# A change to a kernel

A Trainium2 kernel in raw Bass. Each change is traced through the code before it is run; then its result is given, and at the end why.

## The kernel

This version passes the check below. Parts that the changes do not touch are left out, as marked.

~~~python
from contextlib import ExitStack
from dataclasses import dataclass
from typing import Callable
import numpy as np
import concourse.bass as bass
from concourse import mybir
ALU = mybir.AluOpType
ACT = mybir.ActivationFunctionType
AX = mybir.AxisListType
F32 = mybir.dt.float32
F32R = mybir.dt.float32r
BF16 = mybir.dt.bfloat16
I32 = mybir.dt.int32
B, S, D = 32, 128, 128
H, HD = 16, 8
G = 2
NG = B // G
GT = G * S
# ... lines 19 to 21 left out
PARTS = 3
WINDOWS = ((0, PARTS), (1, PARTS), (2, PARTS))
ROWS = sum(hi - lo for lo, hi in WINDOWS) * HD
HALVES = 2
HH = H // HALVES
BASE = 64
# ... lines 28 to 31 left out
class At:
    STEPS = G * RING
    def __init__(self, reg, k):
        self.reg, self.k = reg, k
# ... lines 36 to 49 left out
    def has(self, lo, hi):
        return self.reg is not None or lo <= self.k <= hi
# ... lines 52 to 58 left out
class Semaphores:
    def __init__(self, nc):
        self.nc, self.made, self.kept = nc, [], []
# ... lines 62 to 75 left out
    def clear(self):
        with self.nc.Block() as block:
            @block.gpsimd
            def _(pool):
# ... lines 80 to 82 left out
class Stage:
    def __init__(self, semaphores, name):
        self.semaphores, self.name = semaphores, name
    def __call__(self, label):
        self.semaphores.made.append(self.semaphores.nc.alloc_semaphore(f"{self.name}_{label}"))
        return self.semaphores.made[-1]
    def keep(self, label):
        self.semaphores.kept.append(self.semaphores.nc.alloc_semaphore(f"{self.name}_{label}"))
# ... lines 91 to 98 left out
                emit(At(i, k))
        k = loop_to
    for k in range(k, last + 1):
        emit(At(None, k))
def joined_steps(engine, lead, lead_emit, emit, first, loops, last, handed=None, ask=0):
    def lead_step(t):
        if handed is not None and t.reg is None and t.k == lead.join - ask:
            engine.wait_ge(handed, 1)
        lead_emit(t)
    if lead is None:
        steps(engine, emit, first, loops, last)
        return
    steps(engine, lead_step, lead.begun, lead.loops, lead.join - 1)
    offset = lead.join - first
    for k in range(lead.join, lead.last + 1):
        lead_step(At(None, k))
        emit(At(None, k - offset))
    steps(engine, emit, lead.last + 1 - offset, loops, last)
@dataclass
class Program:
    sp: Callable
    pool: Callable
    dve: Callable
    act: Callable
    pe: Callable
class Ahead:
    def __init__(self):
        self.lead = None
    def steps(self):
        return range(self.lead.first, self.lead.begun)
# ... lines 129 to 141 stand in the diff
        return self.sources(self.splits[self.LATE:])
# ... lines 143 to 149 stand in the diff
            engine.dma_start(staging, source).then_inc(loaded, 16)
    def spread_bias(self, engine, by_rel_stored):
        source, by_rel_dram, _ = self.by_rel
        copies = KVH * S // D
        engine.dma_start(by_rel_dram.ap().rearrange("h (p i) r -> (h p) i r", i=copies), source[:].unsqueeze(1).to_broadcast([D, copies, RELS])).then_inc(by_rel_stored, 16)
    def load_bias(self, sp, by_rel_stored, bias_loaded):
        _, by_rel_dram, bias = self.by_rel
        sp.wait_ge(by_rel_stored, 16)
        for h in range(KVH):
            sp.dma_start(bias[:, h % 2, h // 2, :], bass.AP(by_rel_dram, h * S * RELS + S - 1, [[RELS - 1, S], [1, S]])).then_inc(bias_loaded, 16)
        sp.wait_ge(bias_loaded, 16 * KVH)
    def take_hi(self, nc, act, i, early_loaded, late_loaded, hi_made):
        if i == 0:
            act.wait_ge(early_loaded, 16 * len(self.early()))
        if i == self.n_early():
            act.wait_ge(late_loaded, 16 * len(self.late()))
        whole, hi, _ = self.split_pieces()[i]
        nc.scalar.copy(hi, whole).then_inc(hi_made, 1)
    def take_lo(self, nc, pool, i, hi_made, lo_made):
        whole, hi, lo = self.split_pieces()[i]
        pool.wait_ge(hi_made, i + 1)
        nc.gpsimd.tensor_tensor(lo, whole, hi.bitcast(F32), ALU.subtract).then_inc(lo_made, 1)
    def fold(self, nc, pool, i, folds_loaded, fold_step):
        staging, _, halves, total, factor = self.folds[i]
        if i == 0:
            pool.wait_ge(folds_loaded, 16 * len(self.sources(self.folds)))
        else:
            pool.wait_ge(fold_step, 3 * i)
        nc.gpsimd.tensor_tensor(halves[:], staging[:, 0:2], staging[:, 2:4], ALU.add).then_inc(fold_step, 1)
        pool.wait_ge(fold_step, 3 * i + 1)
# ... lines 180 to 182 left out
class Norm:
    SLOTS = 8
    def __init__(self, nc, ctx):
        def sb(label, shape):
            return ctx.enter_context(nc.sbuf_tensor(label, shape, F32))
        self.stats = sb("norm_stats", [S, self.SLOTS, 6])
        self.moments = sb("norm_moments", [S, self.SLOTS, 2])
        self.var_eps = sb("norm_var_eps", [S, self.SLOTS])
        self.eps = sb("norm_eps", [S, self.SLOTS])
        self.minus_half = sb("norm_minus_half", [S, self.SLOTS])
        self.one = sb("norm_one", [S, self.SLOTS])
        self.mean = sb("norm_mean", [S, B])
        self.rstd = sb("norm_rstd", [S, B])
# ... lines 196 to 218 left out
class Opening:
    PIECES = (0, 4, 8, 16, 24, 32)
    def __init__(self, nc, sem, ctx, a, x_sb, norm, ident, identb, by_rel):
        def sb(label, shape, dt=F32):
            return ctx.enter_context(nc.sbuf_tensor(f"load_{label}", shape, dt))
        self.a, self.x_sb, self.norm, self.ident, self.identb, self.by_rel = a, x_sb, norm, ident, identb, by_rel
        self.table = sb("table", [BUCKETS, REP, D])
        self.table_halves = sb("table_halves", [BUCKETS, 2, D])
        self.table_mean = sb("table_mean", [BUCKETS, D])
        self.buckets = sb("buckets", [BUCKETS, RELS])
        self.ones = sb("ones", [SHIFT, HH, GT], BF16)
        self.stats, self.moments, self.var_eps = sb("stats", [S, B, 6]), sb("moments", [S, B, 2]), sb("var_eps", [S, B])
        self.ident_step, self.stats_taken, self.moments_ready = sem("ident_step"), sem("stats_taken"), sem("moments_ready")
        self.var_ready, self.rstd_ready = sem("var_ready"), sem("rstd_ready")
        self.table_loaded, self.fold_step, self.rel_made, self.rel_ready = sem("table_loaded"), sem("fold_step"), sem("rel_made"), sem("rel_ready")
        self.ones_ready, self.ones_placed = sem("ones_ready"), sem("ones_placed")
        self.x_loaded = [sem(f"x_loaded{i}") for i in range(len(self.PIECES) - 1)]
    def batches(self, i):
        return range(self.PIECES[i], self.PIECES[i + 1])
    def piece_of(self, batch):
        return next(i for i in range(len(self.PIECES) - 1) if batch in self.batches(i))
# ... lines 240 to 246 left out
    def place_ones(self, engine, QK):
        engine.wait_ge(self.ones_ready, 1)
        for p in range(RING):
            for half in range(HALVES):
                at = half * BASE + ROWS
                engine.dma_start(QK[p][at:at + SHIFT, 1], self.ones[:]).then_inc(self.ones_placed, 16)
# ... lines 253 to 284 left out
    def keep_table(self, nc, act, ps_rel):
        act.wait_ge(self.rel_made, 1)
        nc.scalar.copy(self.by_rel[:], ps_rel).then_inc(self.rel_ready, 1)
def head_attention(nc, sem, name, x_sb, norm, ident, identb, QK, layers, mask, scale, prepare, opening, make_lead, staging, make_follow, handed):
    with ExitStack() as ctx:
        tiles = ExitStack()
        def sb(label, shape, dt=F32):
            return tiles.enter_context(nc.sbuf_tensor(f"{name}_{label}", shape, dt))
        def psum(label, shape, dt=F32):
            return tiles.enter_context(nc.psum_tensor(f"{name}_{label}", shape, dt))
# ... lines 295 to 301 left out
        NL = len(layers)
        NB_ALL, NG_ALL = NL * B, NL * NG
        kv_src = [source for _, source in layers]
        wq, wk, wv, wo = ([sb(f"w{c}{i}", [D, D]) for i in range(NL)] for c in "qkvo")
        bq, bk, bv = ([sb(f"b{c}{i}", [D, 1]) for i in range(NL)] for c in "qkv")
        bo = [sb(f"bo{i}", [S, D]) for i in range(NL)]
# ... lines 308 to 321 left out
        qk_dram = [nc.dram_tensor(f"{name}_qk_parts{p}", (2, PARTS, D, GT), BF16) for p in range(RING)]
# ... lines 323 to 335 left out
        loaded, qk_loaded = [sem(f"loaded{i}") for i in range(NL)], [sem(f"qk_loaded{i}") for i in range(NL)]
# ... lines 337 to 339 left out
        prep_early, prep_late, prep_folds = sem("prep_early"), sem("prep_late"), sem("prep_folds")
        prep_hi, prep_lo, prep_fold = sem("prep_hi"), sem("prep_lo"), sem("prep_fold")
# ... lines 342 to 346 left out
        q_made = sem("q_made")
        qk_made = sem("qk_made")
        qk_ready = sem("qk_ready")
        v_made = sem("v_made")
        v_ready = sem("v_ready")
        split_step = sem("split_step")
        qk_stored = [sem.keep(f"qk_stored{p}") for p in range(2)]
        qk_placed = [sem(f"qk_placed{p}") for p in range(RING)]
        max_scored = sem("max_scored")
        max_taken = sem("max_taken")
        shift_hi = sem("shift_hi")
        shiftT_made = sem("shiftT_made")
        shiftT_ready = sem("shiftT_ready")
        shift_placed = [sem(f"shift_placed{p}") for p in range(2)]
        exp_scored = sem("exp_scored")
        exp_done = sem("exp_done")
        pv_done = sem("pv_done")
        spread_ready = sem("spread_ready")
        spread_turned = sem("spread_turned")
        recip_ready = sem("recip_ready")
        o_ready = sem("o_ready")
        oT_made = sem("oT_made")
        oT_ready = sem("oT_ready")
        y_made = sem("y_made")
        x_biased = sem("x_biased")
        x_done = sem("x_done")
        stats_taken = sem("stats_taken")
        LOADS = 4 + 3 * masked
        N_SPLIT = 4 + masked
        SPLITS = N_SPLIT + 4
# ... lines 377 to 389 stand in the diff
            engine.wait_ge(x_done, NB_ALL)
        tiles.close()
        staging.close()
        follow = make_follow(ctx, normed, over, opening and opening.stats[:].rearrange("s b c -> s (b c)"))
        def slot(t, ahead=0):
            return (t.k // G + ahead) % RING
        def layer_of(t, group):
            return min((t.k // G + group) // NG, NL - 1)
        def layer_at(t, batch):
            return min((t.k + batch) // B, NL - 1)
        def kv_of(t, group):
            return xnT if kv_src[layer_of(t, group)] is None else kvT
        def rows_of(half, n):
            return slice(half * BASE, half * BASE + n)
        def heads_of(v):
            return slice(v * HU, (v + 1) * HU)
        def q_turn(t):
            first = t.reg is None and t.k // G == -FA
            return t.k % 2 == (1 if first and lead is not None else 0) and t.has(-2 * FA, 2 * NG_ALL - 2 - 2 * FA)
        def v_heads(tile):
            return tile[:, :, SLOT:SLOT + H * TILE].rearrange("s j (h d) -> s j h d", d=TILE)
        def load_qk_weights(engine, i):
            w = layers[i][0]
            for dst, src in ((wq, w["q"]), (wk, w["k"]), (bq, w["bq"]), (bk, w["bk"])):
                engine.dma_start(dst[i][:], src).then_inc(qk_loaded[i], 16)
        def load_vo_weights(engine, i):
            w = layers[i][0]
            for dst, src in ((wv, w["v"]), (wo, w["o"]), (bv, w["bv"]), (bo, w["bo"])):
                engine.dma_start(dst[i][:], src).then_inc(loaded[i], 16)
        def sp_program(sp):
            if kv_src[0] is not None:
                sp.dma_start(kvT[0][:], kv_src[0][:, 0:GT]).then_inc(kv_loaded[0], 16)
            if opening is not None:
                for i in range(len(Opening.PIECES) - 1):
                    opening.load_x(sp, i)
                opening.place_ones(sp, QK)
            for i in range(0 if opening is None else 1, NL):
# ... lines 427 to 434 left out
            if lead is not None:
                prepare.load(sp, 0, 1, prepare.early(), prep_early)
            follow.sp_start(sp)
            def emit(t):
                if t.has(-2 * LA, 2 * NG_ALL - 1 - 2 * LA):
                    p, half = slot(t, LA), t.k % 2
                    if half == 0:
                        if opening is not None and t.k == -2 * LA:
                            sp.wait_ge(opening.ones_placed, 16 * HALVES * RING)
                        sp.wait_ge(qk_stored[p % 2], t.pair(16, LA, 1))
                        apart(sp, t, turns_sp)
                        need(sp, exp_scored, t.batch(PAIRS))
                        apart(sp, t, turns_sp)
                    row = 0
                    for lo, hi in WINDOWS:
                        n = (hi - lo) * HD
                        source = bass.AP(qk_dram[p], half * HH * GT, [[H * GT, n], [(PARTS + lo) * D * GT, 2], [1, HH * GT]])
                        sp.dma_start(QK[p][half * BASE + row:half * BASE + row + n].rearrange("r c h t -> r c (h t)"), source).then_inc(qk_placed[p], 16)
                        row += n
                if t.has(1 - MA, NB_ALL - MA):
                    p, j = (t.k + MA - 1) // G % RING, (t.k + MA - 1) % G
                    turned = shiftT[(t.k + MA - 1) % 2]
                    sp.wait_ge(shiftT_ready, t.batch(1, MA))
                    apart(sp, t, turns_sp)
                    for i in range(SHIFT):
                        at = ROWS + i
                        sp.dma_start(QK[p][at:at + BASE + 1:BASE, 0, :, j * S:j * S + S], turned[:, i, :]).then_inc(shift_placed[(t.k + MA - 1) % 2], 16)
                to = layer_of(t, FA + 1)
                if kv_src[to] is not None and t.k % 2 == 0 and t.has(-2 * FA, 2 * NG_ALL - 4 - 2 * FA):
                    p = slot(t, FA + 1)
                    need(sp, v_made, t.group(1, FA + 2 - RING))
                    apart(sp, t, turns_sp)
                    need(sp, qk_made, t.group(1, FA + 2 - RING))
                    apart(sp, t, turns_sp)
# ... lines 469 to 475 stand in the diff
                if t.reg is None and 0 <= t.k - CLEAR < CLEARS and follow.sp_clear is not None:
                    follow.sp_clear(sp, t.k - CLEAR)
                if t.reg is None and t.k == NB_ALL - 2 and follow.sp_tables is not None:
                    follow.sp_tables(sp)
            steps(sp, emit, FIRST, LOOPS, LAST)
            follow.sp(sp)
        def pool_program(pool):
            pool.sem_inc(rstd_ready, norm.SLOTS // G)
            if opening is not None:
                opening.make_ident(nc, pool)
            for p in range(RING):
                nc.gpsimd.memset(V[p][:], 0.0).then_inc(v_zeroed, 1)
                if p == 1 and opening is not None:
                    opening.finish(nc, pool, 0)
            pool.wait_ge(v_zeroed, RING)
            for p in range(RING):
                nc.gpsimd.memset(v_heads(V[p])[:, :, :, HD:HD + 1], 1.0).then_inc(v_filled, 1)
            if opening is not None:
                opening.finish(nc, pool, 1)
                opening.finish(nc, pool, 2)
            def split(t):
                a = 0
                made = parts[slot(t, FA) % 2]
                need(pool, qk_stored[slot(t, FA) % 2], t.pair(16, FA))
                apart(pool, t, turns_pool)
                for c in range(2):
                    pool.wait_ge(qk_ready, t.group(2, FA * 2 + c + 1))
                    apart(pool, t, turns_pool)
                    full = qk_full[:, c, :]
                    hi, mid, lo = (made[:, c, r if c == 0 else PARTS - 1 - r] for r in range(PARTS))
# ... lines 506 to 509 left out
                        pool.wait_ge(split_step, t.group(SPLITS, FA * SPLITS + a))
                        apart(pool, t, turns_pool)
                    if masked and c == 0:
                        did(nc.gpsimd.tensor_tensor(qm[:].rearrange("f (j q) -> f j q", j=G), full.rearrange("f (j q) -> f j q", j=G),
                                                    any_all[:].unsqueeze(1).to_broadcast([D, G, S]), ALU.mult))
                        full = qm[:]
                    did(nc.gpsimd.tensor_scalar(hi, full, 1.0, 0.0, ALU.mult, ALU.add))
                    did(nc.gpsimd.tensor_tensor(rest[:], full, hi, ALU.subtract))
                    did(nc.gpsimd.tensor_scalar(mid, rest[:], 1.0, 0.0, ALU.mult, ALU.add))
                    did(nc.gpsimd.tensor_tensor(lo, rest[:], mid, ALU.subtract))
                p = slot(t, FA)
                need(pool, qk_placed[p], t.turn(96, 0, 2 * FA))
                apart(pool, t, turns_pool)
                pool.dma_start(qk_dram[p].ap().rearrange("c r f t -> f (c r) t"), made[:].rearrange("f c r t -> f (c r) t")).then_inc(qk_stored[p % 2], 16)
            def emit(t):
                even = t.k % 2 == 0
                if masked and t.reg is None and t.k == FIRST:
                    pool.wait_ge(mask_step, 8)
                if not even and t.has(1 - 2 * FA, 2 * NG_ALL - 1 - 2 * FA):
                    split(t)
                    of = layer_of(t, FA)
                    if t.k == 2 * (of * NG - FA) + 1:
                        pool.wait_ge(loaded[of], 16 * LOADS)
                    pool.wait_ge(xn_ready, t.group(1, FA + 1))
                    xg = x_sb[:, bass.ds(t.group(G, (FA - of * NG) * G), G), :]
                    nc.gpsimd.tensor_tensor(xg, xg, bo[of][:].unsqueeze(1).to_broadcast([S, G, D]), ALU.add).then_inc(x_biased, 1)
                if opening is not None and t.reg is None and t.k in OPEN_POOL:
                    opening.finish(nc, pool, OPEN_POOL[t.k])
                if even and t.has(4, NB_ALL + 2):
                    pool.wait_ge(moments_ready, t.group(1, -1))
# ... lines 540 to 550 stand in the diff
                if t.reg is None:
                    for j in FRONTS.get(t.k, ()):
                        follow.pool_front(pool, Turn(None, j))
            joined_steps(pool, lead, lead and lead.pool, emit, FIRST, LOOPS, LAST)
            follow.pool(pool)
        def dve_program(dve):
            if opening is not None:
                norm.constants(nc)
                nc.vector.memset(opening.ones[:], 1.0).then_inc(opening.ones_ready, 1)
                opening.take_stats(nc, dve, 0)
                opening.take_stats(nc, dve, 1)
            def read_masks():
                nc.vector.memset(ones[:], 1.0).then_inc(mask_step, 1)
                dve.wait_ge(loaded[0], 16 * LOADS)
                nc.vector.tensor_scalar(keep[:], mask_in[:], 0.0, None, ALU.not_equal).then_inc(mask_step, 1)
                dve.wait_ge(mask_step, 2)
                nc.vector.tensor_reduce(row_any[:], keep[:, 0, :], AX.X, ALU.max).then_inc(mask_step, 1)
            def make_drops():
                dve.wait_ge(mask_step, 4)
                nc.vector.tensor_scalar(any_all[:], ps_xv[:, 0, 0:S], 1.0, None, ALU.min).then_inc(mask_step, 1)
                dve.wait_ge(mask_step, 5)
                nc.vector.tensor_scalar(keep[:], keep[:], -1.0, 1e30, ALU.add, ALU.mult).then_inc(mask_step, 1)
                dve.wait_ge(mask_step, 6)
                nc.vector.tensor_scalar(drop_q[:], keep[:, 0, :], row_any[:, 0:1], None, ALU.mult).then_inc(mask_step, 1)
                nc.vector.tensor_tensor(drop_k[:], keep[:, 1, :], any_all[:], ALU.mult).then_inc(mask_step, 1)
                dve.wait_ge(mask_step, 8)
            def normalise(t):
                need(dve, xnT_made, t.group(1, FA + 1))
                if layer_of(t, FA + 1) > 0:
                    dve.wait_ge(rstd_ready, t.group(1, FA + 2 - NG + norm.SLOTS // G))
# ... lines 581 to 588 left out
            def maxima(t, v):
                if t.has(-MA, NB_ALL - MA - 1):
# ... lines 591 to 595 left out
            def emit(t):
# ... lines 597 to 600 left out
                if t.has(3, NB_ALL + 2):
# ... lines 602 to 604 left out
                if t.has(1 - MA, NB_ALL - MA):
# ... lines 606 to 610 left out
                if not odd and t.has(4, NB_ALL + 2):
# ... lines 612 to 619 left out
                if t.has(1, NB_ALL):
# ... lines 621 to 626 left out
                if t.has(2, NB_ALL + 1):
# ... lines 628 to 635 left out
                if t.reg is None:
                    for j in FRONTS.get(t.k, ()):
                        follow.dve_front(dve, Turn(None, j))
                    if t.k == NB_ALL - 1:
                        follow.dve_logits(dve)
                    if t.k == NB_ALL:
                        follow.dve_choose(dve)
                    if t.k == NB_ALL + 1:
# ... lines 644 to 650 left out
        def act_program(act):
# ... lines 652 to 659 left out
            def emit(t):
                now, nxt, prev = t.has(0, NB_ALL - 1), t.has(1 - MA, NB_ALL - MA), t.has(1, NB_ALL)
# ... lines 662 to 669 left out
                if t.has(2, NB_ALL + 1):
# ... lines 671 to 675 left out
                    nc.scalar.activation(oT[:], ps_out[:, 0, :], ACT.Identity, bias=bv[of][:, 0:1]).then_inc(oT_ready, 1)
# ... lines 677 to 680 left out
                if t.reg is None and t.k == NB_ALL:
                    follow.act_route(act)
                if front:
                    act.wait_ge(xnT_made, t.group(1, FA + 1))
                    need(act, qk_made, t.group(1, FA + 1 - RING))
                    need(act, v_made, t.group(1, FA + 1 - RING))
                    nc.scalar.copy(xnT[slot(t, FA)][:], ps_xv[:, 0, :]).then_inc(xnT_ready, 1)
                if now:
                    exponents(t, 1)
                if q_turn(t):
                    if t.k // G == layer_of(t, FA) * NG - FA:
                        act.wait_ge(qk_loaded[layer_of(t, FA)], 64)
                    act.wait_ge(q_made, t.group(1, FA + 1))
                    need(act, split_step, t.group(SPLITS, (FA - 1) * SPLITS + N_SPLIT))
                    nc.scalar.activation(qk_full[:, 0, :], ps_qk[:, 0, :], ACT.Identity, bias=bq[layer_of(t, FA)][:, 0:1]).then_inc(qk_ready, 1)
                if t.k % 2 == 1 and t.has(1 - 2 * FA, 2 * NG_ALL - 1 - 2 * FA):
                    act.wait_ge(qk_made, t.group(1, FA + 1))
                    need(act, split_step, t.group(SPLITS, FA * SPLITS))
                    nc.scalar.activation(qk_full[:, 1, :], ps_qk[:, 1, :], ACT.Identity, bias=bk[layer_of(t, FA)][:, 0:1]).then_inc(qk_ready, 1)
                if t.k % 2 == 1 and t.has(1 - 2 * VA, 2 * NG_ALL - 1 - 2 * VA):
                    if t.k == 1 - 2 * VA:
                        act.wait_ge(v_filled, RING)
                    act.wait_ge(v_made, t.group(1, VA + 1))
                    need(act, pv_done, t.group(PAIRS * G, 0))
                    nc.scalar.copy(v_heads(V[slot(t, VA)])[:, :, :, 0:HD], ps_xv[:, 1, :].rearrange("s (j h d) -> s j h d", j=G, d=HD)).then_inc(v_ready, 1)
                if lead is None and t.reg is None and BULK[0] <= t.k < BULK[1]:
                    prepare.load(act, t.k - BULK[0], BULK[1] - BULK[0], prepare.early(), prep_early)
                if opening is not None and t.reg is None and t.k == LAST - 8:
                    act.wait_ge(opening.rel_ready, 1)
                    prepare.spread_bias(act, by_rel_stored)
                if t.reg is None and WORK <= t.k < WORK + 16 and prepare.folds:
                    prepare.load(act, t.k - WORK, 16, prepare.sources(prepare.folds), prep_folds)
# ... lines 713 to 725 stand in the diff
                    for j in FRONTS.get(t.k, ()):
                        follow.act_front(act, Turn(None, j))
            joined_steps(act, lead, lead and lead.act, emit, FIRST, LOOPS, LAST, handed)
            follow.act(act)
        def pe_program(pe):
            if opening is not None:
                pe.wait_ge(opening.ident_step, 3)
            def count_masks():
                pe.wait_ge(mask_step, 3)
                nc.tensor.matmul(ps_xv[:, 0, 0:S], ones[:], keep[:, 1, :], start=True, stop=True).then_inc(mask_step, 1)
            def take_banks(t):
                if t.k == FIRST:
                    pe.wait_ge(lead.qk_ready, 2 * NG - 2)
                if t.k == 1 - 2 * FA:
                    pe.wait_ge(lead.qk_ready, 2 * NG)
                if t.k == -MA:
                    pe.wait_ge(lead.biased, B)
                if t.k == 0:
                    pe.wait_ge(lead.pT_ready, B)
                    pe.wait_ge(lead.v_ready, NG)
                    pe.wait_ge(lead.o_ready, B)
                if t.k == 1:
                    pe.wait_ge(lead.x_done, B)
            def scores(t, v):
                with_max, with_exp = t.has(-MA, NB_ALL - MA - 1), t.has(0, NB_ALL - 1)
                q_of, e_of = (t.k + MA) // G % RING, slot(t)
                max_of, exp_of = (slice(j * S, (j + 1) * S) for j in ((t.k + MA) % G, t.k % G))
                if with_max:
                    if v == 0:
                        pe.wait_ge(qk_placed[q_of], t.turn(96, 1, MA))
# ... lines 756 to 803 left out
            def project_q(t):
# ... lines 805 to 809 left out
                if t.has(1 - MA, NB_ALL - MA):
                    pe.wait_ge(shiftT_ready, t.batch(1, MA))
                nc.tensor.matmul(ps_qk[:, 0, :], wq[of][:], xnT[p][:], start=True, stop=True).then_inc(q_made, 1)
            def project_k(t):
# ... lines 814 to 817 left out
                if t.has(1 - MA, NB_ALL - MA):
# ... lines 819 to 849 left out
            def emit(t):
                even = t.k % 2 == 0
                now, nxt, prev = t.has(0, NB_ALL - 1), t.has(1 - MA, NB_ALL - MA), t.has(1, NB_ALL)
# ... lines 853 to 864 left out
                if t.has(2, NB_ALL + 1):
# ... lines 866 to 873 left out
                if t.has(2, NB_ALL + 1):
# ... lines 875 to 883 left out
                if t.reg is None:
                    if t.k == NB_ALL - 3:
                        pe.wait_ge(max_taken, PAIRS * NB_ALL)
# ... lines 887 to 896 left out
KVH, WD = 4, 64
FEAT = KVH * WD
REP = H // KVH
RELS = 2 * S
# ... lines 901 to 921 left out
def shared_heads(nc, sem, name, x_sb, norm, ident, folded, bias, ctx, bank_scores, bank_pT_v, bank_o, bank_xy, bank_k, bank_q):
    def sb(label, shape, dt=F32, side="left"):
        return ctx.enter_context(nc.sbuf_tensor(f"{name}_{label}", shape, dt, side=side))
# ... lines 925 to 970 left out
    def dve_step(t):
# ... lines 972 to 982 left out
        if t.has(-AHEAD, B - 1 - AHEAD):
# ... lines 984 to 986 left out
            nc.vector.tensor_tensor(scores[p][:], ps_scores[:, :, 0:2 * S].rearrange("q r (j k) -> q r j k", j=2), bias[:], ALU.add).then_inc(biased, 1)
# ... lines 988 to 1008 left out
    def act_step(t):
# ... lines 1010 to 1020 left out
        if t.has(-2, B - 3):
            act.wait_ge(max_ready, t.batch(1, 3))
            need(act, probs_ready, t.batch(1, 2))
            for s in range(KVH):
                last = nc.scalar.activation(E[:, s, :], scores[t.k % 2][:, s // 2, s % 2, :], ACT.Exp, bias=neg_max[t.k % 2][:, s:s + 1], accum_out=sums[:, s:s + 1])
# ... lines 1026 to 1120 left out
CHUNKS = (
    [(None, True)] * 2 + [(e, True) for e in range(EXP) for _ in range(2)],
# ... lines 1123 to 1156 left out
def experts(nc, sem, name, x_sb, norm, ident, QK, w, small, matrices, layer, out, ctx, normed, over):
# ... lines 1158 to 1161 left out
    n_up = sum(up for _, up in chunks)
# ... lines 1163 to 1166 left out
    def sb(label, shape, dt=F32, stack=ctx):
        return stack.enter_context(nc.sbuf_tensor(f"{name}_{label}", shape, dt))
# ... lines 1169 to 1196 left out
    def psum(label, shape):
        return ctx.enter_context(nc.psum_tensor(f"{name}_{label}", shape, F32))
# ... lines 1199 to 1243 left out
    def before(of, c):
        return sum(x <= c for x in of)
# ... lines 1246 to 1353 left out
    def route_find(dve, h, choice):
        these = half_of(h, B)
        source, top = (probs, others)[choice][:, these], best[:, choice, these]
        did(nc.vector.tensor_reduce(top, source, AX.X, ALU.max))
        did(nc.vector.tensor_tensor(hit[:, these], source, per_token(top), ALU.is_equal))
# ... lines 1359 to 1393 left out
    def dve_rest(dve):
# ... lines 1395 to 1434 left out
        def take_lo(t, c, group=0):
            if c in lo_by_dve:
                b = buffer(t, c, group)
                dve.wait_ge(hi_ready, t.batch(C, group * C + c + 1))
                need(dve, down_done, t.batch(C, group * C + c + 1 - HB))
                nc.vector.tensor_tensor(hidden_lo[b][:], hidden[b][:], hidden_hi[b][:].bitcast(F32), ALU.subtract).then_inc(lo_dve, 1)
        def emit(t):
            now, prev = t.has(0, NMG - 1), t.has(1, NMG)
            for c in range(C):
                if now:
                    make_hidden(t, c)
                if now and c > 0:
                    take_lo(t, c - 1)
                if prev and c == 0:
                    take_lo(t, C - 1, -1)
# ... lines 1450 to 1494 left out
    def act_rest(act):
# ... lines 1496 to 1502 left out
        def take_hi(t, c, group=0):
            b = buffer(t, c, group)
            act.wait_ge(hidden_ready, t.batch(C, group * C + c + 1))
            need(act, down_done, t.batch(C, group * C + c + 1 - HB))
            nc.scalar.copy(hidden_hi[b][:], hidden[b][:]).then_inc(hi_ready, 1)
# ... lines 1508 to 1513 left out
        def emit(t):
            now, prev = t.has(0, NMG - 1), t.has(1, NMG)
            for c in range(C):
                if now and not (t.reg is None and t.k == 0 and c < AHEAD):
                    squash(t, c)
                if now and c > 0:
                    take_hi(t, c - 1)
                if prev and c == 0:
                    take_hi(t, C - 1, -1)
# ... lines 1523 to 1551 left out
    def pe_rest(pe):
        over(pe)
        pe.sem_inc(y_turned, 1)
        def three(out, hi, lo, rhs_hi, rhs_lo, start, stop):
            nc.tensor.matmul(out, hi, rhs_hi, start=start, stop=False, skip_group_check=True)
            nc.tensor.matmul(out, lo, rhs_hi, start=False, stop=False, skip_group_check=True)
            return nc.tensor.matmul(out, hi, rhs_lo, start=False, stop=stop, skip_group_check=True)
# ... lines 1559 to 1624 left out
def sparse_experts(nc, sem, name, x_sb, norm, ident, QK, w, small, matrices, ctx, normed, over, blank, ahead):
    def sb(label, shape, dt=F32, stack=ctx):
        return stack.enter_context(nc.sbuf_tensor(f"{name}_{label}", shape, dt))
    def psum(label, shape):
        return ctx.enter_context(nc.psum_tensor(f"{name}_{label}", shape, F32))
# ... lines 1630 to 1641 left out
    before, ones = sb("before", [S, S], BF16), sb("ones", [S, S], BF16)
# ... lines 1643 to 1683 left out
    scattered = [[sem.keep(f"scattered{h}_{choice}") for choice in range(2)] for h in range(2)]
# ... lines 1685 to 1827 left out
    def route_find(dve, h, choice):
        these = half(h, B)
        source, top = (probs, others)[choice][:, these], best[:, choice, these]
        if choice == 0:
            dve.wait_ge(squashed, 2 * h + 2)
        did(nc.vector.tensor_reduce(top, source, AX.X, ALU.max))
        did(nc.vector.tensor_tensor(hit[:, these], source, per_token(top), ALU.is_equal))
# ... lines 1835 to 1887 left out
    def dve_rest(dve):
# ... lines 1889 to 1894 left out
        def take_lo(u):
            dve.wait_ge(hi_ready, u + 1)
            need(dve, last_done, u - 2)
            nc.vector.tensor_tensor(hT_lo[u % 3][:], ps_hT[:, u % 2, 0:F], hT_hi[u % 3][:].bitcast(F32), ALU.subtract).then_inc(lo_ready, 1)
# ... lines 1899 to 1919 left out
        for u in range(FIRST, LAST + 1):
# ... lines 1921 to 1924 left out
            if exists(u + TURN_H):
                take_lo(u + TURN_H)
# ... lines 1927 to 1977 left out
    def act_rest(act):
# ... lines 1979 to 1983 left out
        def take_hi(u):
            act.wait_ge(hT_made, u + 1)
            need(act, last_done, u - 2)
            nc.scalar.copy(hT_hi[u % 3][:], ps_hT[:, u % 2, 0:F]).then_inc(hi_ready, 1)
# ... lines 1988 to 1998 left out
        for u in range(FIRST, LAST + 1):
            if exists(u + LAG):
                squash(u + LAG)
            if exists(u + TURN_H):
                take_hi(u + TURN_H)
# ... lines 2004 to 2011 left out
            for front, at in enumerate(LEAD_FRONT):
                if u - at in (2, 4, 6):
                    ahead.lead.act_early(front, (u - at) // 2 - 1)
# ... lines 2015 to 2037 left out
    def pe_rest(pe):
# ... lines 2039 to 2065 left out
        def last_products(u):
# ... lines 2067 to 2071 left out
            for c in range(2):
                at = bass.ds(expert[u] * 2 + c, 1) if routed(u) else slice(c, c + 1)
                both = down[:, at].rearrange("f a p d -> f (a p d)")
# ... lines 2075 to 2095 left out
        for u in range(FIRST, LAST + 1):
# ... lines 2097 to 2111 left out
            for front, at in enumerate(LEAD_FRONT):
                if u - at in (1, 3, 5):
                    ahead.lead.pe_early(front, (u - at) // 2)
# ... lines 2115 to 2120 left out
def decoder(nc, a, out):
    scale = HD ** -0.5
    with ExitStack() as ctx:
        def sb(stack, label, shape, dt=F32):
            return stack.enter_context(nc.sbuf_tensor(label, shape, dt))
# ... lines 2126 to 2128 left out
        bias = sb(ctx, "bias", [S, 2, 2, S])
# ... lines 2130 to 2132 left out
        def heads(sem, name, layers, mask, prepare, opening, make_lead, staging, make_follow):
            names = ("q", "k", "v", "o", "bq", "bk", "bv", "bo")
            return head_attention(nc, sem, name, x_sb, norm, ident, identb, QK, [({c: a[f"{layer}_{c}"] for c in names}, kv) for layer, kv in layers],
                           mask, scale, prepare, opening, make_lead, staging, make_follow, None if make_lead is None else handed)
        def counts(layer):
            n = len(CHUNKS[layer])
            return {"gate": n, "up": sum(up for _, up in CHUNKS[layer]), "down": n}
        def matrices(stack, layer):
            if layer == 0:
                n = (EXP + 1) * 2
                return [*(sb(stack, f"experts0_gate_up_{part}", [128, 2 * n, 128], F32R) for part in ("hi", "lo")), sb(stack, "experts0_down", [128, n, 2, 128], F32R)]
            return [sb(stack, f"experts{layer}_{kind}_{part}", [128, n, 128], F32R)
                    for kind, n in counts(layer).items() for part in ("hi", "lo")]
        def splits(staging, layer, made):
            whole = [sb(staging, f"experts{layer}_whole{i}", [128, len(CHUNKS[layer]), 128]) for i in range(Prepare.LATE)]
            if layer == 0:
                gate_up_hi, gate_up_lo, down = made
                n = (EXP + 1) * 2
                first, second = slice(0, n), slice(n, 2 * n)
                return [(whole[0], a["experts0_gate_up"][:, first], gate_up_hi[:, first], gate_up_lo[:, first]),
                        (whole[1], a["experts0_gate_up"][:, second], gate_up_hi[:, second], gate_up_lo[:, second]),
                        (whole[0], a["experts0_down"], down[:, :, 0, :], down[:, :, 1, :])]
            return [(whole[i % Prepare.LATE][:, 0:n], a[f"experts{layer}_{kind}"], *made[2 * i:2 * i + 2])
                    for i, (kind, n) in enumerate(counts(layer).items())]
        def router_tiles(stack, layer):
            return [sb(stack, f"experts{layer}_{c}", [D, n]) for c, n in (("router", SLOTS), ("router_bias", SLOTS), ("rank", EXP))]
        def mixture(sem, layer, small, made):
            name = f"experts{layer}"
            def follow(stack, normed, over, blank):
                w = {c: a[f"{name}_{c}"] for c in ("router", "router_bias", "rank")}
                if layer == 0:
                    w["tables"] = a[f"{name}_tables"]
                    return sparse_experts(nc, sem, name, x_sb, norm, ident, QK, w, small, made, stack, normed, over, blank, ahead)
                return experts(nc, sem, name, x_sb, norm, ident, QK, w, small, made, layer, out, stack, normed, over)
            return follow
        with ExitStack() as shared:
            folded = [sb(shared, f"shared1_{c}", [D, FEAT]) for c in "qkvo"]
            with ExitStack() as first:
                made = matrices(first, 0)
                small = router_tiles(first, 0)
                with ExitStack() as staging:
                    by_rel = sb(staging, "by_rel", [D, RELS])
                    by_rel_dram = nc.dram_tensor("by_rel_dram", (KVH, S, RELS), F32)
                    to_split = splits(staging, 0, made)
                    halves = sb(staging, "halves", [D, 2, FEAT])
                    folds = [(sb(staging, f"shared1_{c}_whole", [D, REP, FEAT]), a[f"shared1_{c}"], halves, total, factor)
# ... lines 2179 to 2185 stand in the diff
                made = matrices(second, 1)
                small = router_tiles(second, 1)
                with ExitStack() as staging:
                    shared_sem = sems.stage("shared1")
                    def lead(stack, *banks):
                        ahead.lead = shared_heads(nc, shared_sem, "shared1", x_sb, norm, ident, folded, bias, stack, *banks)
                        first_sems.release()
                        return ahead.lead
                    late = heads(sems.stage("cross1"), "cross1", (("cross1", a["ctxT"]),), (a["mask"], a["maskT"]), Prepare(splits(staging, 1, made)), None,
                          lead, staging, mixture(sems.stage("experts1"), 1, small, made))
        with nc.Block() as block:
            @block.sync
            def _(sp):
                early.sp(sp)
                sp.sem_inc(finished, 1)
                sp.wait_ge(handed, 1)
                late.sp(sp)
            @block.gpsimd
            def _(pool):
                early.pool(pool)
                pool.wait_ge(finished, 4)
                for run in used:
                    pool.sem_clear(run)
                pool.sem_inc(handed, 1)
                late.pool(pool)
            @block.vector
            def _(dve):
                early.dve(dve)
                dve.sem_inc(finished, 1)
                late.dve(dve)
            @block.scalar
            def _(act):
# ... lines 2218 to 2221 left out
            def _(pe):
# ... lines 2223 to 2227 left out
def head_weights(name, wq, bq, wk, bk, wv, bv, wo, bo):
    each = H * HD // wk.shape[0]
    def heads(m):
        return np.repeat(m.reshape(-1, HD, *m.shape[1:]), each if m.shape[0] != H * HD else 1, axis=0)
# ... lines 2232 to 2234 left out
    def width_first(m):
        return np.swapaxes(heads(m), 0, 1).reshape(H * HD, *m.shape[1:])
# ... lines 2237 to 2242 left out
def layout(i):
# ... lines 2244 to 2252 left out
    def chunked(m):
        return np.moveaxis(m.reshape(m.shape[0], m.shape[1], -1, 128), 1, 0).reshape(m.shape[1], -1, 128)
    def chunked_down(m):
        return np.swapaxes(m.reshape(-1, 128, m.shape[-1]), 0, 1)
    def padded(*columns):
        m = np.zeros((columns[0].shape[0], SLOTS), np.float32)
        at = 0
        for c in columns:
            m[:, at:at + c.shape[1]] = c
            at += c.shape[1]
# ... lines 2263 to 2273 left out
    F = f["w1"].shape[2]
# ... lines 2275 to 2287 left out
    bucket = (np.abs(rel)[:, None] >= np.array(BOUNDS)).sum(1) + 16 * (rel > 0)
# ... lines 2289 to 2292 left out
def kernel(**inputs):
# ... lines 2294 to 2297 left out
    aps = {k[3:]: nc.dram_tensor(k, v.shape, mybir.dt.from_np(v.dtype), kind="ExternalInput").ap() for k, v in arrays.items()}
# ... lines 2299 to 2301 left out
~~~

## The check

Each version is built for the chip and then run in the instruction-level simulator with its race detector on. The run must end, and the outputs must be finite and agree with the reference within bounds. A version can fail by a data race, a semaphore race, a deadlock, NaN or inf, wrong values, a read of memory that it has not written, or a refusal by the build. The simulator fills memory that was never written with NaN and refuses most reads of bytes that still belong to an earlier tile. The race detector takes semaphore waits and drains, with what follows from them, as order. Queue order serves between TensorE's matmuls and transposes, except in the row-tile case below; on another engine it does not order a compute instruction's write after an earlier compute instruction's read, whatever the distance. It also counts as data races, when nothing orders them, two engines on one PSUM bank and 32-partition quadrant, reads included; two matmuls from different row tiles of one tiling mode into one bank and quadrant; and two Pool instructions in which different Q7 cores both read or both write the same 16 partitions, the cores being counted from each operand's start partition. A wait on an engine's compute instruction covers its earlier compute instructions. Most reads of SBUF or PSUM bytes last written under another tensor's name are refused, padding included.

## Change 1, to the kernel above

~~~diff
--- before.py
+++ after.py
@@ -129,13 +129,14 @@
 class Prepare:
     LATE = 2
     PIECES = 4
-    def __init__(self, splits=(), folds=(), by_rel=None):
-        self.splits, self.folds, self.by_rel = splits, folds, by_rel
-    def cuts(self, n):
-        at = [n * i // self.PIECES for i in range(self.PIECES + 1)]
+    def __init__(self, splits=(), folds=(), by_rel=None, shares=1):
+        self.splits, self.folds, self.by_rel, self.shares = splits, folds, by_rel, shares
+    def cuts(self, n, shares=1):
+        pieces = self.PIECES * shares
+        at = [n * i // pieces for i in range(pieces + 1)]
         return [slice(lo, hi) for lo, hi in zip(at, at[1:]) if hi > lo]
     def split_pieces(self):
-        return [(whole[:, cut], hi[:, cut], lo[:, cut]) for whole, source, hi, lo in self.splits for cut in self.cuts(source.shape[1])]
+        return [(whole[:, cut], hi[:, cut], lo[:, cut]) for whole, source, hi, lo in self.splits for cut in self.cuts(source.shape[1], self.shares)]
     def early(self):
         return self.sources(self.splits[:self.LATE])
     def late(self):
@@ -143,7 +144,7 @@
     def sources(self, found):
         return [(staging[:, cut], source[:, cut]) for staging, source, *_ in found for cut in self.cuts(source.shape[1])]
     def n_early(self):
-        return sum(len(self.cuts(source.shape[1])) for _, source, *_ in self.splits[:self.LATE])
+        return sum(len(self.cuts(source.shape[1], self.shares)) for _, source, *_ in self.splits[:self.LATE])
     def load(self, engine, step, of_steps, pieces, loaded):
         each = -(-len(pieces) // of_steps)
         for staging, source in pieces[step * each:(step + 1) * each]:
@@ -377,13 +378,12 @@
         FIRST, LAST = -2 * FA - 1, NB_ALL + 2
         LOOPS = [(i * B + 4, i * B + (20 if NL > 1 else 12)) for i in range(NL)]
         WORK, BULK = LOOPS[0][1], (-4, 4)
-        EACH = 2 if NL > 1 else 1
         LATE_LOAD = [WORK + 9 + 2 * i for i in range(4)] if NL > 1 else [WORK + 6, WORK + 7]
-        LATE_SPLIT, FOLDS = (NB_ALL - 11, NB_ALL - 7) if NL > 1 else (WORK + 10, NB_ALL - 12)
+        LATE_SPLIT, FOLDS = (NB_ALL - 12, NB_ALL - 7) if NL > 1 else (WORK + 10, NB_ALL - 12)
         CLEAR = NB_ALL - CLEARS + 1
         FRONTS = {NB_ALL - 4: (-1,), NB_ALL - 3: (0, 1), NB_ALL - 2: (2, 3), NB_ALL - 1: (4,), NB_ALL: (5,), NB_ALL + 2: (6,)}
         OPEN_POOL, OPEN_DVE = {1 - 2 * FA: 3, 3 - 2 * FA: 4}, {FIRST: 2, FIRST + 1: 3, FIRST + 2: 4}
-        SPLIT_PIECES = prepare.n_early()
+        SPLIT_PIECES, LATE_PIECES = prepare.n_early(), Prepare.PIECES * prepare.shares
         def normed(engine, group):
             engine.wait_ge(rstd_ready, norm.SLOTS // G + NG_ALL - NG + (group + 1) * MG // G)
         def over(engine):
@@ -469,7 +469,7 @@
                     sp.dma_start(kvT[p][:], kv_src[to][:, bass.ds(t.group(GT, (FA + 1 - to * NG) * GT), GT)]).then_inc(kv_loaded[p], 16)
                 if t.reg is None and prepare.splits and t.k in LATE_LOAD:
                     if t.k == LATE_LOAD[0]:
-                        sp.wait_ge(prep_lo, Prepare.PIECES)
+                        sp.wait_ge(prep_lo, LATE_PIECES)
                     prepare.load(sp, LATE_LOAD.index(t.k), len(LATE_LOAD), prepare.late(), prep_late)
                 if prepare.by_rel is not None and t.k == LAST:
                     prepare.load_bias(sp, by_rel_stored, bias_loaded)
@@ -540,11 +540,11 @@
                     apart(pool, t, turns_pool)
                     norm.finish(nc, pool, (t.k - 4) % norm.SLOTS, t.group(G, (-2 - layer_of(t, -2) * NG) * G), G, var_ready, t.group(1, -1), rstd_ready)
                 if t.reg is None and prepare.splits:
-                    if 1 <= t.k - WORK <= EACH * SPLIT_PIECES and (t.k - WORK - 1) % EACH == 0:
-                        prepare.take_lo(nc, pool, (t.k - WORK - 1) // EACH, prep_hi, prep_lo)
+                    if 1 <= t.k - WORK <= SPLIT_PIECES:
+                        prepare.take_lo(nc, pool, t.k - WORK - 1, prep_hi, prep_lo)
                     if 0 <= t.k - FOLDS < len(prepare.folds):
                         prepare.fold(nc, pool, t.k - FOLDS, prep_folds, prep_fold)
-                    if 0 <= t.k - LATE_SPLIT - 1 < Prepare.PIECES:
+                    if 0 <= t.k - LATE_SPLIT - 1 < LATE_PIECES:
                         prepare.take_lo(nc, pool, SPLIT_PIECES + t.k - LATE_SPLIT - 1, prep_hi, prep_lo)
                 if t.reg is None and t.k == WORK and follow.pool_blank is not None:
                     follow.pool_blank(pool)
@@ -713,13 +713,13 @@
                 if opening is not None and t.reg is None and t.k == FIRST + 7:
                     opening.keep_table(nc, act, ps_pv[:, 0:RELS])
                 if t.reg is None and prepare.splits:
-                    if 0 <= t.k - WORK < EACH * SPLIT_PIECES and (t.k - WORK) % EACH == 0:
-                        prepare.take_hi(nc, act, (t.k - WORK) // EACH, prep_early, prep_late, prep_hi)
-                    if 0 <= t.k - LATE_SPLIT < Prepare.PIECES:
+                    if 0 <= t.k - WORK < SPLIT_PIECES:
+                        prepare.take_hi(nc, act, t.k - WORK, prep_early, prep_late, prep_hi)
+                    if 0 <= t.k - LATE_SPLIT < LATE_PIECES:
                         prepare.take_hi(nc, act, SPLIT_PIECES + t.k - LATE_SPLIT, prep_early, prep_late, prep_hi)
                 if t.reg is None:
                     if t.k == NB_ALL - 3:
-                        act.wait_ge(prep_lo, SPLIT_PIECES + Prepare.PIECES)
+                        act.wait_ge(prep_lo, SPLIT_PIECES + LATE_PIECES)
                         need(act, prep_fold, 3 * len(prepare.folds))
                         if prepare.by_rel is not None:
                             act.wait_ge(by_rel_stored, 16)
@@ -2179,7 +2179,7 @@
                              for c, total, factor in zip("qkvo", folded, (1.0, 1.0 / REP, 1.0 / REP, 1.0))]
                     opening = Opening(nc, first_sems.stage("load"), staging, a, x_sb, norm, ident, identb, by_rel)
                     early = heads(first_sems.stage("heads0"), "heads0", (("self0", None), ("cross0", a["ctxT"])), None,
-                          Prepare(to_split, folds, (by_rel, by_rel_dram, bias)), opening, None, staging,
+                          Prepare(to_split, folds, (by_rel, by_rel_dram, bias), 2), opening, None, staging,
                           mixture(first_sems.stage("experts0"), 0, small, made))
                 used = first_sems.runs(first_sems.made)
             with ExitStack() as second:
~~~

### Trace

1. The diff, hunk by hunk.
 - `Prepare`: new field `shares`; `cuts(n, shares)` gives `4 * shares` slices. `split_pieces` and `n_early` use it; `sources` (the DMA pieces) keeps 4 per source.
 - Constants: `EACH` goes, `LATE_SPLIT` for NL > 1 moves from `NB_ALL - 11` to `NB_ALL - 12`, and `LATE_PIECES` is added.
 - SP: the wait before the late load becomes `prep_lo >= LATE_PIECES`.
 - Pool: the `take_lo` schedule for early and late pieces (`whole`, `hi`, `lo`, `prep_hi`, `prep_lo`).
 - ACT: the `take_hi` schedule, and the final wait `prep_lo >= SPLIT_PIECES + LATE_PIECES`.
 - `decoder`: the heads0 `Prepare` gets `shares` 2; cross1 keeps 1.

2. Numbers for heads0. Layers are self0 and cross0, so NL = 2, NB_ALL = 64, LAST = 66. `LOOPS` is [(4, 20), (36, 52)] and WORK = 20. LATE_LOAD is 29, 31, 33, 35. LATE_SPLIT is 52, FOLDS is 57. For cross1, NL = 1, NB_ALL = 32, WORK = 12.

3. How many pieces? Each layer-0 source has `n = (EXP + 1) * 2` entries in dimension 1. The value of EXP is in left-out lines. With `shares` 2, `at = [n * i // 8 ...]`, and every slice is non-empty when n >= 8, that is EXP >= 3. Then `n_early()` = 8 + 8 = 16, the third source gives 8 more, and `split_pieces()` has 24 entries. With EXP = 2 there would be only 18 entries while `LATE_PIECES` is 8, so late indices 12 to 19 would leave the list. A top-two router with so few experts is unlikely, so 16 and 8 are used below.

4. DMA side. `sources` still calls `self.cuts(source.shape[1])` with the default 1, so early has 8 DMAs and late has 4. `take_hi` waits `16 * len(self.early())` = 128 at i = 0, which covers all of `whole[0]` and `whole[1]` whatever the compute slices are. At i = 16 it waits `prep_late >= 64`. Both counts match what `load` increments: late has 4 pieces over 4 steps, one each. The loads for `prep_early` run at steps -4 to 3, 8 pieces over 8 steps. This part agrees.

5. Does the late load overwrite `whole[0]` too soon? The third split stages in `whole[0]`, whose early readers are pieces 0 to 7. The old wait was 4 because there were 4 pieces; the new one is `prep_lo >= 8`. Each `take_lo` first does `pool.wait_ge(hi_made, i + 1)`, so `prep_lo` at 8 implies that `prep_hi` reached 8, and both readers of each piece have finished. Closed by the line `sp.wait_ge(prep_lo, LATE_PIECES)`. Pool reaches i = 7 at step 28, with no dependence on SP's late load.

6. ACT, early pieces. The condition is `t.reg is None and prepare.splits` and `0 <= t.k - WORK < 16`: steps 20 to 35, one piece each, i = 0 at 20, i = 8 at 28, i = 15 at 35. The steps between the loops are 20 to 35, all static (`reg` is None). All 16 are emitted, and `prep_hi` reaches 16.

7. Pool, early pieces. The condition is `1 <= t.k - WORK <= 16`, under the same `t.reg is None`. That asks for t.k = 21 to 36: i = 0 at 21, i = 7 at 28, i = 14 at 35, i = 15 at 36. Which kind of step is 36? The second pair in `LOOPS` is (1 * 32 + 4, 1 * 32 + 20) = (36, 52). The body of `steps` is mostly left out, but what is printed has `emit(At(i, k))` inside the loop, then `k = loop_to`, then `emit(At(None, k))` afterwards. A loop starting at 36 makes step 36 the first one with a register, so `t.reg is None` is false there.

8. Is some other call able to emit i = 15? The late branch uses `SPLIT_PIECES + t.k - LATE_SPLIT - 1`, so its indices are 16 to 23. Pool of heads0 has `lead` None, so `joined_steps` falls to plain `steps(engine, emit, first, loops, last)` and gives no additional static step. The old schedule, `(t.k - WORK - 1) % EACH == 0` with EACH = 2, took i = 7 last at t.k = 35, the last static step before the loop. One trip per step with 16 pieces goes one step past it. So `take_lo(15)` is never issued.

9. Late pieces. ACT runs steps 52 to 59 for i = 16 to 23; the loop ends at `loop_to` = 52, so 52 is static. Pool runs 53 to 60. `take_lo(16)` waits `prep_hi >= 17`, reached at ACT's step 52. These waits use the piece index and `prep_hi`, so the missing piece 15 does not hold them up. Pool therefore adds 8 more. Folds on Pool run from 57 and wait `3 * i` on `prep_fold`, untouched.

10. Sum of `prep_lo`. Its only printed increment is in `take_lo`, `.then_inc(lo_made, 1)`. Early calls 15 plus late calls 8 give 23. At t.k = 61, ACT executes `act.wait_ge(prep_lo, SPLIT_PIECES + LATE_PIECES)`, which is 24. Nothing raises 23 further, so ACT stays there. The steps for batches 61 onward need ACT's exponents, copies and activations; PE, Pool and DVE then wait on ACT as well, and no engine supplies the missing increment.

11. Would something show earlier? The missing piece also leaves the last slice of `gate_up_lo` unwritten, and its reader would read unwritten memory. Those readers are the expert products behind the blocked point. The operands of the new, smaller pieces are the same kinds of slices as before: a ScalarE copy and a Pool subtract on SBUF, legal on both. No tile grows.

12. cross1. `shares` is 1, so `SPLIT_PIECES` is 5 as before, `LATE_PIECES` = 4, EACH was already 1, and LATE_SPLIT there is unchanged at WORK + 10. With WORK = 12, early hi takes 12 to 16 and lo 13 to 17, after its only loop (4, 12). Nothing alters there.

13. Weighing. The missing `take_lo(15)` is certain on every schedule, since it is decided when the instructions are emitted. It turns into an unreachable count of 24 before any reader of the unwritten slice. The remaining uncertainty is the unseen body of `steps`. The forecast is a hang on ACT at step 61 of heads0.

Verdict before the run: it deadlocks (chance of passing: 4 in 100).

### Result

The version deadlocked.

~~~text
DeadlockException: Deadlock detected!
simulate(): machine quiescent with 33 timeline(s) still parked — deadlock:
  core 0 I-11121: parked on SemWait { wait: SyncWait { sync_type: semaphore, id: 135, ant_name: Some("heads0_prep_lo"), wait_mode: sem_ge_imm, wait_value: Some(24), wait_reg: None }, receive_overhead_ns: 4 }
  core 0 I-17828: parked on SemWait { wait: SyncWait { sync_type: semaphore, id: 184, ant_name: Some("experts0_xnT_ready"), wait_mode: sem_ge_imm, wait_value: Some(2), wait_reg: None }, receive_overhead_ns: 29 }
  core 0 I-2746: parked on SemWait { wait: SyncWait { sync_type: semaphore, id: 185, ant_name: Some("experts0_xh_ready"), wait_mode: sem_ge_imm, wait_value: Some(2), wait_reg: None }, receive_overhead_ns: 35 }
[cut]
~~~

## Trying a fix

Steps 7 and 10 found it: the shown wait on heads0_prep_lo for 24 can reach only 23, because piece 15 falls on register step 36. The message is cut. Its missing subtract needs a static Pool step; LATE_SPLIT, 52, keeps piece order. cross1 needs no extra call.

~~~diff
--- before.py
+++ after.py
@@ -545,4 +545,6 @@
                     if 0 <= t.k - FOLDS < len(prepare.folds):
                         prepare.fold(nc, pool, t.k - FOLDS, prep_folds, prep_fold)
+                    if NL > 1 and t.k == LATE_SPLIT:
+                        prepare.take_lo(nc, pool, SPLIT_PIECES - 1, prep_hi, prep_lo)
                     if 0 <= t.k - LATE_SPLIT - 1 < LATE_PIECES:
                         prepare.take_lo(nc, pool, SPLIT_PIECES + t.k - LATE_SPLIT - 1, prep_hi, prep_lo)
~~~

Pool now issues pieces 0 to 14 at steps 21 to 35, piece 15 at 52 and 16 to 23 at 53 to 60, so `prep_lo` reaches 24. Piece 15 waits for `prep_hi` 16, which ACT supplies at 35, and `whole[1]` is not reloaded by the late split. The guard leaves cross1 alone. The remaining risk is a later fault that the hang hid, or a value of EXP too small for eight pieces. Chance of passing: 88 in 100.

The patched version passed the check.

The run confirms that the hang is gone and that the outputs agree; the patched version was not run on a chip. The patch cures the fault by issuing the missing subtract. It gives up the one-step lag for piece 15, copied at 35 and subtracted at 52. Taking the early subtracts on ACT's step is another, untried place. The forecast's "value of EXP too small" was already excluded: the wait for 24 means 16 + 8.

## Why change 1 failed

A wait is met only by increments that were emitted. The early and late schedules sit under `t.reg is None`, so every trip, those of the engine that works a step later included, must fall on some static step. That rule is in the code. Before the change, `EACH` spread half as many pieces over every second step, which left room for Pool's lag.

A chip would hang too: the code contains only 23 increments, and the Trainium skill's page on debugging hangs lists unsatisfiable semaphore waits as a cause.

The trace in hindsight. The trace's forecast was right. Step 7 decided it, and steps 8 to 10 carried it to the count. Step 9 has one slip: folds "wait `3 * i` on `prep_fold`" holds from i = 1, while fold 0 waits on `prep_folds`; nothing rests on it.

Step 3 guessed that EXP is at least 3; the wait value settles the counts, excluding the 12-entry early case. Step 7 rested on the left-out body of `steps`; the deadlock and the pass after one added call support its reading. Step 11's unwritten slice of `gate_up_lo` stems from the same missing call, and the failing run reported no read of it. The patched version issues that call, so it does not have it.

To carry over. When a change packs more pieces into a fixed run of unrolled steps, count the trips of each engine separately, the one that works a step later included, and compare the last step with the start of the next register loop and the sum with the final wait.
